# A change to a kernel

A Trainium2 kernel in Tile for eight cores. Each change is traced through the code before it is run; then its result is given, and at the end why.

## The inputs

From the reference program:

~~~python
kernel_name = 'mk_adaln_d1_jaxref_r4_11f3d8'
~~~

The reference program's inputs, by name, type and shape, before any split over the cores:

~~~text
L0_attn_hidden_states: bfloat16 [4, 1024, 512]
L0_attn_q_w: bfloat16 [512, 512]
L0_attn_q_b: bfloat16 [512]
L0_attn_k_w: bfloat16 [32, 512]
L0_attn_k_b: bfloat16 [32]
L0_attn_v_w: bfloat16 [32, 512]
L0_attn_v_b: bfloat16 [32]
L0_attn_o_w: bfloat16 [512, 512]
L0_attn_o_b: bfloat16 [512]
L0_ffn_SU_ug: bfloat16 [512]
L0_ffn_SU_dp: bfloat16 [2048]
L0_ffn_Wscale_ug: bfloat16 [4096]
L0_ffn_Wscale_dp: bfloat16 [512]
L0_ffn_W_up: bfloat16 [2048, 512]
L0_ffn_W_gate: bfloat16 [2048, 512]
L0_ffn_W_down: bfloat16 [512, 2048]
L0_c: bfloat16 [4, 512]
L0_wmod: bfloat16 [512, 3072]
~~~

## The kernel

This version passes the check below.

~~~python
import math
from contextlib import ExitStack
from itertools import chain, islice
import ml_dtypes
import numpy as np
import concourse.bass as bass
from concourse import mybir
from concourse.libnrt import ArmIdentity
from concourse.replica_groups import get_dma_mask_from_physical
BF = mybir.dt.bfloat16
F32 = mybir.dt.float32
AF = mybir.ActivationFunctionType
OP = mybir.AluOpType
AX = mybir.AxisListType
def input_shard_spec():
    ab = ("core_a", "core_b")
    abh = ("core_a", "core_b", "hbm")
    return {
        "L0_attn_hidden_states": (ab, None, None),
        "L0_wmod": (None, abh),
        "L0_ffn_W_up": (abh, None),
        "L0_ffn_W_gate": (abh, None),
        "L0_ffn_W_down": (abh, None),
    }
def _had(n):
    h = np.array([[1.0]])
    while h.shape[0] < n:
        h = np.block([[h, h], [h, -h]])
    return h
def _consts():
    ident = np.eye(128)
    h128 = _had(128)
    a4 = np.zeros((128, 128))
    h4 = _had(4)
    for i in range(32):
        for c in range(4):
            for c2 in range(4):
                a4[i * 4 + c, c2 * 32 + i] = h4[c, c2]
    a16 = np.zeros((128, 128))
    h16 = _had(16)
    for d in range(8):
        for c in range(16):
            for c2 in range(16):
                a16[d * 16 + c, c2 * 8 + d] = h16[c, c2]
    k = np.arange(128)
    tri = (k[:, None] <= k[None, :]).astype(np.float64)
    return np.concatenate([ident, h128, a4, a16, tri], axis=1).astype(ml_dtypes.bfloat16)
def _flags():
    f = np.zeros((2, 128, 4))
    for p in range(2):
        for s in range(4):
            f[p, :, s] = 1.0 if (s % 2 == 1) == (p == 0) else 0.0
    return f.astype(ml_dtypes.bfloat16)
PLACE = {ArmIdentity(k, n=128).logical: ArmIdentity(k, n=128).pa for k in range(128)}
def _route(arm, rank):
    to = PLACE[arm.logical - arm.logical % 8 + rank]
    return to, get_dma_mask_from_physical(arm.pa.phys, to.phys)
def _arrivals(arm):
    first = arm.logical - arm.logical % 8
    return sum(bin(get_dma_mask_from_physical(PLACE[first + r].phys, PLACE[first].phys)).count("1") for r in range(1, 8))
RC_MIN, RC_MAX = 1e-30, 1e20
OWN = ([0, 3, 4, 7], [1, 2, 5, 6])
def kernel(tc, ins, outs):
    nc = tc.nc
    x_in = ins["L0_attn_hidden_states"]
    out = outs[0]
    pid = nc.partition_id()
    par = pid % 2
    cst_d = nc.inline_tensor(_consts(), name="cst_tab")
    flg_d = nc.inline_tensor(_flags(), name="flg_tab")
    with (
        ExitStack() as stack,
        tc.sbuf_pool(name="w", bufs=1) as P,
        tc.sbuf_pool(name="work", bufs=2) as W,
        tc.psum_pool(name="pS", bufs=2) as PS,
        tc.psum_pool(name="pA", bufs=1) as PA,
        tc.psum_pool(name="pM", bufs=3) as PM,
    ):
        slow = []
        def mm(name, dtype=F32, shape=None):
            if slow:
                return PS.tile(shape or [128, 512], dtype, name=name, tag="ps")
            return PM.tile(shape or [128, 512], dtype, name=name, tag="mm")
        cst = P.tile([128, 640], BF, name="cst")
        ident = cst[:, 0:128]
        h128 = cst[:, 128:256]
        a4 = cst[:, 256:384]
        a16 = cst[:, 384:512]
        tri = cst[:, 512:640]
        crow = P.tile([4, 512], BF, name="crow")
        wm = P.tile([128, 4, 384], BF, name="wm")
        xo = P.tile([128, 4, 512], BF, name="xo")
        kvw = P.tile([64, 512], BF, name="kvw")
        qw = P.tile([128, 4, 512], BF, name="qw", tag="t4")
        NR = 65
        rows = P.tile([NR, 128], BF, name="rows")
        vbr = P.tile([1, 32], BF, name="vbr")
        flg = P.tile([128, 4], BF, name="flg")
        raw = P.tile([128, 3, 8, 128], BF, name="raw", tag="t6")
        ow = P.tile([128, 4, 512], BF, name="ow")
        modx = P.tile([128, 8, 8], F32, name="modx")
        wug = [P.tile([128, 8, 2, 4, 128], BF, name=f"wug{h}") for h in range(2)]
        wdn = P.tile([128, 8, 16, 64], BF, name="wdn")
        gat = [P.tile([128, 8, 512], BF, name=f"gat{s}") for s in range(3)]
        gat3 = [P.tile([128, 8, 256], BF, name=f"gat3{c}") for c in range(2)]
        kTt = [P.tile([128, 512], BF, name=f"kT{t}") for t in range(2)]
        vxt = [P.tile([128, 4, 33], BF, name=f"vx{t}") for t in range(2)]
        cc = stack.enter_context(tc.collective(
            replica_groups=[list(range(8))],
            shared_outs=[modx[:], wug[0][:], wug[1][:], wdn[:], kTt[1][:], vxt[1][:]]
            + [g[:] for g in gat + gat3], sems=10))
        stack.enter_context(tc.manual_schedule(engines={
            mybir.EngineType.PE, mybir.EngineType.Activation, mybir.EngineType.DVE,
            mybir.EngineType.Pool, mybir.EngineType.SP}))
        def raw_src(n):
            return ins[n][:, :].flatten().rearrange("(g q p) -> q g p", q=128, p=128)
        for i, w in enumerate(("L0_ffn_W_up", "L0_ffn_W_gate")):
            nc.scalar.dma_start(out=raw[:, i, 0:4, :], in_=raw_src(w)[:, 0:4, :])
        rowsu = P.tile([4, 128], BF, name="rowsu")
        nc.gpsimd.dma_start(out=rowsu[:], in_=ins["L0_ffn_SU_ug"].rearrange("(c p) -> c p", p=128))
        ones = P.tile([128, 128], BF, name="ones")
        nc.vector.memset(ones[:], 1.0)
        warm = P.tile([128, 8], F32, name="warm")
        nc.scalar.activation(warm[:], ones[:, 0:8], AF.Tanh)
        mine_mod = P.tile([128, 8, 8], F32, name="mine_mod")
        nc.vector.memset(mine_mod[:], 0.0)
        vm = P.tile([128, 4, 33], BF, name="vm")
        nc.vector.memset(vxt[0][:, :, 32:33], 1.0)
        mhalf = P.tile([128, 4], F32, name="mhalf")
        nc.vector.memset(mhalf[:], -0.5)
        own_t = [par, 3 - par, par + 4, 7 - par]
        nc.sync.dma_start(out=crow[:], in_=ins["L0_c"][:, :])
        nc.sync.dma_start(out=cst[:], in_=cst_d[:, :])
        for s in range(4):
            nc.sync.dma_start(out=xo[:, s, :], in_=x_in[0, bass.ds(own_t[s] * 128, 128), :])
        nc.sync.dma_start(out=wm[:], in_=ins["L0_wmod"].rearrange("(k p) n -> p k n", p=128))
        nc.sync.dma_start(out=qw[:], in_=ins["L0_attn_q_w"].rearrange("(k p) n -> p k n", p=128))
        nc.sync.dma_start(out=kvw[0:32, :], in_=ins["L0_attn_k_w"][:, :])
        nc.sync.dma_start(out=kvw[32:64, :], in_=ins["L0_attn_v_w"][:, :])
        r0 = 0
        for n, k in (("L0_attn_q_b", 4), ("L0_ffn_SU_ug", 4), ("L0_ffn_SU_dp", 16), ("L0_attn_o_b", 4),
                     ("L0_ffn_Wscale_dp", 4), ("L0_ffn_Wscale_ug", 32)):
            q = nc.sync if k == 32 or n == "L0_ffn_SU_dp" else nc.gpsimd
            q.dma_start(out=rows[r0:r0 + k, :], in_=ins[n].rearrange("(c p) -> c p", p=128))
            r0 += k
        kb_row = ins["L0_attn_k_b"].rearrange("(o n) -> o n", o=1)
        nc.gpsimd.dma_start(out=rows[64:65, :].rearrange("o (g n) -> o g n", g=4),
                            in_=kb_row.unsqueeze(1).to_broadcast([1, 4, 32]))
        nc.sync.dma_start(out=vbr[:], in_=ins["L0_attn_v_b"].rearrange("(o n) -> o n", o=1))
        nc.sync.dma_start(out=ow[:], in_=ins["L0_attn_o_w"].rearrange("(k p) n -> p k n", p=128))
        nc.sync.dma_start(out=flg[:], in_=flg_d[bass.ds(par, 1), :, :].rearrange("o p f -> p (o f)"))
        class LN:
            def __init__(self, n):
                self.n = n
                self.mv = W.tile([128, 4, 2], F32, name="mv", bufs=3)
                self.rs = W.tile([128, 4], F32, name="rs", bufs=3)
                self.nm = W.tile([128, 4], F32, name="nm", bufs=3)
            def stat(self, i, src):
                st = W.tile([128, 6], F32, name="st", bufs=4)
                nc.vector.bn_stats(st[:], src)
                nc.vector.bn_aggr(self.mv[:, i, :], st[:])
            def root(self, a, b):
                ve = W.tile([128, 4], F32, name="ve", bufs=3)
                nc.vector.tensor_scalar(ve[:, a:b], self.mv[:, a:b, 1], 1e-5, 0.0, OP.add, OP.add)
                nc.gpsimd.tensor_tensor(out=self.rs[:, a:b], in0=ve[:, a:b], in1=mhalf[:, a:b], op=OP.pow)
            def neg(self, a, b):
                nc.vector.scalar_tensor_tensor(self.nm[:, a:b], self.mv[:, a:b, 0], -1.0, self.rs[:, a:b],
                                               OP.mult, OP.mult)
            def act(self, i, dst, src):
                nc.scalar.activation(dst, src, AF.Identity, bias=self.nm[:, i:i + 1], scale=self.rs[:, i:i + 1])
            def pool(self, i, dst, src):
                nc.gpsimd.tensor_scalar(dst, src, self.mv[:, i, 0:1], self.rs[:, i:i + 1], OP.subtract, OP.mult)
            def dve(self, i, dst, src):
                nc.vector.tensor_scalar(dst, src, self.mv[:, i, 0:1], self.rs[:, i:i + 1], OP.subtract, OP.mult)
        def heat(n):
            dum = mm("dum")
            for _ in range(n):
                nc.tensor.matmul(dum[:], ones[:], cst[:, 0:512], start=True, stop=True)
        mine_dn = P.tile([128, 16, 64], BF, name="mine_dn")
        mine_ug = [P.tile([128, 2, 4, 128], BF, name=f"mine_ug{h}") for h in range(2)]
        def send_ug(h):
            inc = cc.remote_dma_broadcast_einops(
                wug[h][:].rearrange("p r a c n -> p r (a c n)"), mine_ug[h][:].rearrange("p a c n -> p (a c n)"),
                remote_sem=cc.sems[1 + h], repeat="R p f -> S p R f")
            cc.wait_inc(cc.sems[1 + h], inc, acquire=[wug[h][:]])
        def ug_first(h, p1):
            for i in range(2):
                for g in range(4):
                    nc.tensor.matmul(p1[i][:, g, :], raw[:, i, 4 * h + g, :], a4, start=True, stop=True)
        def ug_copy(p1):
            s1s = []
            for i in range(2):
                s1 = W.tile([128, 4, 4, 32], BF, name="s1")
                nc.scalar.copy(s1[:].rearrange("p c g i -> p g c i"), p1[i].rearrange("p g (c i) -> p g c i", c=4))
                s1s.append(s1)
            return s1s
        def prep_ug(h):
            p1 = [mm("p1", shape=[128, 4, 128])[:] for _ in range(2)]
            ug_first(h, p1)
            yield
            s1s = ug_copy(p1)
            yield
            for i in range(2):
                p2 = mm("p2", shape=[128, 4, 128])
                nc.tensor.matmul(p2[:], h128, s1s[i][:], start=True, stop=True)
                nc.vector.tensor_tensor(out=mine_ug[h][:, i, :, :], in0=p2[:],
                                        in1=sus[:, 0:4].unsqueeze(2).to_broadcast([128, 4, 128]), op=OP.mult)
                if i == 0:
                    yield
            send_ug(h)
            yield
        def prep_dn():
            s1s = []
            for g4 in range(2):
                p1 = mm("p1", shape=[128, 4, 128])
                for g in range(4):
                    nc.tensor.matmul(p1[:, g, :], raw[:, 2, 4 * g4 + g, :], a16, start=True, stop=True)
                s1 = W.tile([128, 4, 128], BF, name="s1")
                nc.vector.tensor_copy(out=s1[:], in_=p1[:])
                s1s.append(s1)
                yield
            for g4 in range(2):
                p3 = mm("p3", shape=[128, 4, 16, 8])
                nc.tensor.matmul(p3[:], h128, s1s[g4][:], start=True, stop=True)
                nc.vector.tensor_tensor(
                    out=mine_dn[:].rearrange("p c (g d) -> p g c d", d=8)[:, 4 * g4:4 * g4 + 4, :, :],
                    in0=p3[:],
                    in1=sus[:, 4:20].unsqueeze(1).unsqueeze(3).to_broadcast([128, 4, 16, 8]), op=OP.mult)
                if g4 == 0:
                    yield
            inc = cc.remote_dma_broadcast_einops(
                wdn[:].rearrange("p r c n -> p r (c n)"), mine_dn[:].rearrange("p c n -> p (c n)"),
                remote_sem=cc.sems[3], repeat="R p f -> S p R f")
            cc.wait_inc(cc.sems[3], inc, acquire=[wdn[:]])
            yield
        qT = P.tile([128, 4, 512], BF, name="qT")
        def xn_t(ss, pts=None):
            pts = pts or [PS.tile([128, 2, 512], BF, name="pth", tag="ps") for _ in range(2)]
            for s in ss:
                for c in range(4):
                    nc.tensor.transpose(pts[c // 2][:, c % 2, 128 * s:128 * s + 128],
                                        xn[:, s, 128 * c:128 * c + 128], ident)
            return pts
        def h_evac(pts, act, c0, c1):
            for ch in range(4):
                dst, src = hT[:, ch, c0:c1], pts[ch // 2][:, ch % 2, c0:c1]
                if (ch < 2) == act:
                    if act:
                        nc.scalar.activation(dst, src, AF.Identity, bias=modc[:, SA + ch:SA + ch + 1],
                                             scale=modc[:, CA + ch:CA + ch + 1])
                    else:
                        nc.vector.tensor_scalar(dst, src, modc[:, CA + ch:CA + ch + 1],
                                                modc[:, SA + ch:SA + ch + 1], OP.mult, OP.add)
        def k_proj():
            pkk = PA.tile([128, 512], F32, name="pkk", tag="pa")
            for c0 in (0, 256):
                cs = slice(c0, c0 + 256)
                for k in range(4):
                    nc.tensor.matmul(pkk[:, cs], kwT[:, k, :, :], hT[:, k, cs], start=(k == 0), stop=(k == 3))
                nc.vector.tensor_scalar(kTt[0][:, cs], pkk[:, cs], cols[:, KB:KB + 1], 0.0, OP.add, OP.add)
                yield
        def to_sibling(sem, pairs):
            for arm in tc.SwitchCoreId([mybir.EngineType.Pool], n=128):
                to, mask = _route(arm, arm.logical % 8 ^ 1)
                for d, a in pairs:
                    cc.remote_dma(d, a, remote_sem=cc.sems[sem], pid=to.pnc, routing_id=to.rid, dma_engine_mask=mask)
                inc = len(pairs) * bin(mask).count("1")
            return inc
        def v_proj():
            pv = mm("pv", shape=[128, 4, 32])
            for s in range(4):
                for k in range(4):
                    nc.tensor.matmul(pv[:, s, :], hT[:, k, 128 * s:128 * s + 128], vwT[:, k, :],
                                     start=(k == 0), stop=(k == 3))
            nc.vector.tensor_tensor(out=vxt[0][:, :, 0:32], in0=pv[:],
                                    in1=vbb[:].unsqueeze(1).to_broadcast([128, 4, 32]), op=OP.add)
        def q_slot(s, share):
            c0 = 128 * s
            pqs = [mm("pq", shape=[128, 2, 128]) for _ in range(2)]
            for f in range(4):
                for k in range(4):
                    nc.tensor.matmul(pqs[f % 2][:, f // 2, :], qwT[:, k, 128 * f:128 * f + 128], hT[:, k, c0:c0 + 128],
                                     start=(k == 0), stop=(k == 3))
            for f in range(4):
                dst, src = qT[:, f, c0:c0 + 128], pqs[f % 2][:, f // 2, :]
                if share and f % 2 == 0:
                    nc.scalar.activation(dst, src, AF.Identity, bias=cols[:, f:f + 1], scale=1.0)
                else:
                    nc.vector.tensor_scalar(dst, src, cols[:, f:f + 1], 0.0, OP.add, OP.add)
        def q_two():
            for f in range(4):
                pq = mm("pq", shape=[128, 256])
                for k in range(4):
                    nc.tensor.matmul(pq[:], qwT[:, k, 128 * f:128 * f + 128], hT[:, k, 256:512],
                                     start=(k == 0), stop=(k == 3))
                nc.vector.tensor_scalar(qT[:, f, 256:512], pq[:], cols[:, f:f + 1], 0.0, OP.add, OP.add)
                yield
        gob = P.tile([128, 512], BF, name="gob")
        gb = P.tile([128, 512], F32, name="gb")
        woT = P.tile([128, 4, 512], BF, name="woT", tag="t4")
        xr = P.tile([128, 4, 512], BF, name="xr")
        def row_bcast(e, dst):
            dgs = []
            for o in range(4):
                dg = W.tile([128, 128], BF, name="dg", bufs=4)
                nc.gpsimd.tensor_scalar(dg[:], ident, brow[:, e, o:o + 1], 0.0, OP.mult, OP.add)
                dgs.append(dg)
            yield
            pb = mm("pb")
            for o in range(4):
                nc.tensor.matmul(pb[:, 128 * o:128 * o + 128], ones[:], dgs[o][:], start=True, stop=True)
            nc.vector.tensor_copy(out=dst[:], in_=pb[:])
            yield
        def xr_steps():
            for s in range(4):
                nc.gpsimd.tensor_tensor(out=xr[:, s, :], in0=xo[:, s, :], in1=gob[:], op=OP.add)
                yield
        def wo_steps():
            for o in range(4):
                nc.gpsimd.tensor_scalar(ow[:, o, :], ow[:, o, :], gates[:, 0, o:o + 1], 0.0, OP.mult, OP.add)
            yield
            for k in range(4):
                pt = mm("pto", BF, [128, 1024])
                for o in range(4):
                    nc.tensor.transpose(pt[:, 128 * o:128 * o + 128], ow[:, o, 128 * k:128 * k + 128], ident)
                nc.vector.tensor_copy(out=woT[:, k, :], in_=pt[:, 0:512])
                yield
        gates = P.tile([128, 2, 4], F32, name="gates")
        sgh = P.tile([128, 16], F32, name="sgh")
        wprod = P.tile([128, 16], F32, name="wprod")
        brow = P.tile([128, 2, 4], F32, name="brow")
        modc = P.tile([128, 24], F32, name="modc")
        SA, CA, GA, SB, CB, GB = (4 * v for v in range(6))
        QB, SUG, SDP, OB, WSD, WSU, WSG, KB = 0, 4, 8, 24, 28, 32, 48, 64
        pcT = mm("pcT", BF, [128, 4, 4])
        for k in range(4):
            nc.tensor.transpose(pcT[:, k, :], crow[:, 128 * k:128 * k + 128], ident[0:4, 0:4])
        cth = P.tile([128, 4, 4], F32, name="cth")
        nc.scalar.activation(cth[:], pcT[:], AF.Tanh, scale=0.5)
        csT = P.tile([128, 4, 4, 2], BF, name="csT")
        nc.vector.scalar_tensor_tensor(csT[:], cth[:].unsqueeze(3).to_broadcast([128, 4, 4, 2]), 1.0,
                                       pcT[:].unsqueeze(3).to_broadcast([128, 4, 4, 2]), OP.add, OP.mult)
        heat(3)
        pe1 = PS.tile([128, 2, 4, 128], F32, name="pe1", tag="ps")
        ug_first(0, [pe1[:, i, :, :] for i in range(2)])
        s1s = ug_copy([pe1[:, i, :, :] for i in range(2)])
        heat(1)
        psu = PA.tile([128, 4], BF, name="psu", tag="pa")
        nc.tensor.transpose(psu[:], rowsu[:], ident[0:4, 0:4])
        sug = P.tile([128, 4], F32, name="sug")
        nc.scalar.activation(sug[:], psu[:], AF.Copy, scale=1.0 / math.sqrt(512.0))
        pe2 = PS.tile([128, 2, 4, 128], F32, name="pe2", tag="ps")
        for i in range(2):
            nc.tensor.matmul(pe2[:, i, :, :], h128, s1s[i][:], start=True, stop=True)
        for i in range(2):
            for c in range(4):
                nc.scalar.activation(mine_ug[0][:, i, c, :], pe2[:, i, c, :], AF.Copy, scale=sug[:, c:c + 1])
        xn = P.tile([128, 4, 512], BF, name="xn", tag="t8a")
        hT = P.tile([128, 4, 512], BF, name="hT", tag="t8b")
        lo = LN(4)
        lo.stat(0, xo[:, 0, :])
        lo.stat(1, xo[:, 1, :])
        lo.root(0, 2)
        lo.stat(2, xo[:, 2, :])
        pmod = mm("pmod", shape=[128, 3, 8])
        for j in range(3):
            for k in range(4):
                nc.tensor.matmul(pmod[:, j, :], wm[:, k, 128 * j:128 * j + 128], csT[:, k, :, :],
                                 start=(k == 0), stop=(k == 3))
        lo.stat(3, xo[:, 3, :])
        nc.vector.tensor_scalar(mine_mod[:, :, 0:3], pmod[:].rearrange("p j s -> p s j"), 0.5, 0.0, OP.mult, OP.add)
        lo.root(2, 4)
        inc = cc.remote_dma_broadcast_einops(modx[:], mine_mod[:], remote_sem=cc.sems[0],
                                             rearrange="R p S f -> S p R f")
        cc.wait_inc(cc.sems[0], inc, acquire=[modx[:]])
        send_ug(0)
        lo.dve(0, xn[:, 0, :], xo[:, 0, :])
        lo.dve(1, xn[:, 1, :], xo[:, 1, :])
        lo.dve(2, xn[:, 2, :], xo[:, 2, :])
        lo.dve(3, xn[:, 3, :], xo[:, 3, :])
        qwT = P.tile([128, 4, 512], BF, name="qwT")
        kwT = P.tile([128, 4, 4, 32], BF, name="kwT")
        vwT = P.tile([128, 4, 32], BF, name="vwT")
        def qw_t(k, act):
            pt = mm("ptq", BF, [128, 1024])
            for o in range(4):
                nc.tensor.transpose(pt[:, 128 * o:128 * o + 128], qw[:, o, 128 * k:128 * k + 128], ident)
            if act:
                nc.scalar.copy(qwT[:, k, :], pt[:, 0:512])
            else:
                nc.vector.tensor_copy(out=qwT[:, k, :], in_=pt[:, 0:512])
        heat(3)
        prow = mm("prow", BF, [128, 1024])
        nc.tensor.transpose(prow[:, 0:NR], rows[:], ident[0:NR, 0:NR])
        cols = P.tile([128, NR], F32, name="cols")
        pvb = PA.tile([128, 32], F32, name="pvb", tag="pa")
        nc.tensor.matmul(pvb[:], ones[0:1, :], vbr[:], start=True, stop=True)
        vbb = P.tile([128, 32], F32, name="vbb")
        nc.vector.tensor_copy(out=cols[:], in_=prow[:, 0:NR])
        nc.vector.tensor_copy(out=vbb[:], in_=pvb[:])
        qw_t(0, True)
        pts = xn_t(range(0, 2))
        qw_t(1, True)
        pk = mm("pk", BF, [128, 1024])
        for k in range(4):
            nc.tensor.transpose(pk[:, 64 * k:64 * k + 64], kvw[:, 128 * k:128 * k + 128], ident[0:64, 0:64])
        pkv = pk[:, 0:256].rearrange("p (k t f) -> p k t f", k=4, t=2)
        nc.scalar.copy(kwT[:], pkv[:, :, 0, :].unsqueeze(2).to_broadcast([128, 4, 4, 32]))
        nc.scalar.copy(vwT[:], pkv[:, :, 1, :])
        xn_t(range(2, 4), pts)
        nc.vector.tensor_copy(out=modc[:].rearrange("p (r j) -> p r j", j=3), in_=modx[:, :, 0:3])
        for v in (CA, CB):
            nc.vector.tensor_scalar(modc[:, v:v + 4], modc[:, v:v + 4], 1.0, 0.0, OP.add, OP.add)
        sus = P.tile([128, 20], F32, name="sus")
        nc.vector.tensor_scalar(sus[:, 0:4], cols[:, SUG:SUG + 4], 1.0 / math.sqrt(512.0), 0.0, OP.mult, OP.add)
        nc.vector.tensor_scalar(sus[:, 4:20], cols[:, SDP:SDP + 16], 1.0 / math.sqrt(2048.0), 0.0, OP.mult, OP.add)
        for c in (0, 256):
            h_evac(pts, True, c, c + 256)
            h_evac(pts, False, c, c + 256)
        qw_t(2, False)
        qw_t(3, False)
        kp = k_proj()
        next(kp)
        G = nc.gpsimd
        for e, v in enumerate((GA, GB)):
            sg = W.tile([128, 4], F32, name="sg4")
            G.tensor_scalar(sg[:], modc[:, v:v + 4], 0.0, 0.0, OP.is_ge, OP.add)
            mg = W.tile([128, 4], F32, name="mg4")
            G.tensor_scalar(mg[:], modc[:, v:v + 4], 0.25, 0.0, OP.max, OP.add)
            ml = W.tile([128, 4], F32, name="ml4")
            G.tensor_scalar(ml[:], modc[:, v:v + 4], -0.25, 0.0, OP.min, OP.add)
            G.tensor_tensor(out=mg[:], in0=mg[:], in1=ml[:], op=OP.subtract)
            G.tensor_tensor(out=mg[:], in0=mg[:], in1=sg[:], op=OP.mult)
            G.tensor_tensor(out=gates[:, e, :], in0=mg[:], in1=ml[:], op=OP.add)
        G.tensor_tensor(out=brow[:, 0, :], in0=gates[:, 0, :], in1=cols[:, OB:OB + 4], op=OP.mult)
        G.tensor_tensor(out=brow[:, 1, :], in0=gates[:, 1, :], in1=cols[:, WSD:WSD + 4], op=OP.mult)
        ug1, pdn, wo = prep_ug(1), prep_dn(), wo_steps()
        ro, rb, xrs = row_bcast(0, gob), row_bcast(1, gb), xr_steps()
        next(ro)
        q_slot(0, True)
        next(kp)
        cc.wait_inc(cc.sems[8], to_sibling(8, [(kTt[1][:], kTt[0][:])]), acquire=[kTt[1][:]])
        next(wo)
        v_proj()
        cc.wait_inc(cc.sems[9], to_sibling(9, [(vxt[1][:], vxt[0][:])]), acquire=[vxt[1][:]])
        q2 = q_two()
        qTs = P.tile([128, 4, 384], BF, name="qTs")
        def swap(a, b):
            for h in (0, 64):
                nc.sync.dma_start(out=qTs[h:h + 64, :, a - 128:b - 128], in_=qT[64 - h:128 - h, :, a:b])
            yield
        def q_one():
            q_slot(1, False)
            yield from swap(128, 256)
            for i, w in enumerate(("L0_ffn_W_up", "L0_ffn_W_gate")):
                nc.sync.dma_start(out=raw[:, i, 4:8, :], in_=raw_src(w)[:, 4:8, :])
            nc.sync.dma_start(out=raw[:, 2, :, :], in_=raw_src("L0_ffn_W_down"))
            yield
        def vms():
            nc.gpsimd.tensor_tensor(out=vm[:], in0=vxt[1][:],
                                    in1=flg[:].unsqueeze(2).to_broadcast([128, 4, 33]), op=OP.mult)
            nc.vector.tensor_scalar(sgh[:], cols[:, WSG:WSG + 16], 0.5, 0.0, OP.mult, OP.add)
            nc.vector.tensor_tensor(out=wprod[:], in0=sgh[:], in1=cols[:, WSU:WSU + 16], op=OP.mult)
            yield
        scale = 1.0 / math.sqrt(32.0)
        t8a = P.tile([128, 2, 4, 512], BF, name="t8a", tag="t8a")
        attn = t8a[:, 0, :, :]
        xn2 = t8a[:, 1, :, :]
        x1 = P.tile([128, 4, 512], BF, name="x1")
        units = [(0, gp, kind, 0) for kind in "ot" for gp in range(2)]
        for s in range(1, 4):
            for gp in range(2):
                units += [(s, gp, "o", s), (s, gp, "t", s)] + [(s, gp, w, j) for j in range(s) for w in "ot"]
        n = len(units)
        avs = {3: [0, 1], 4: [2, 3]}
        for i in range(4, n, 2):
            avs[i + 2] = [i + 1, i]
        avo = [e for i in sorted(avs) for e in avs[i]]
        avpos = {}
        for s in range(4):
            for gp in range(2):
                es = [e for e in avo if units[e][:2] == (s, gp)]
                for e in es:
                    avpos[e] = (e == es[0], e == es[-1])
        ps_of, pt_of, pa_of = {}, {}, {}
        rcs = P.tile([128, 8, 8, 1], F32, name="rcs")
        def qk4(a):
            for i in (a, a + 1):
                ps_of[i] = PS.tile([128, 2, 4, 128], F32, name="ps", tag="ps")
            for i in (a, a + 1):
                s, gp, kind, j = units[i]
                t, kc = int(kind == "t"), 128 * j
                for u in range(2):
                    if s == 0 or i == a:
                        r, q = 64 * gp + 32 * u, qT[:, :, 128 * s:128 * s + 128]
                    else:
                        r, q = 64 * (1 - gp) + 32 * u, qTs[:, :, 128 * (s - 1):128 * s]
                    nc.tensor.matmul(ps_of[i][:, u, :, :], kTt[t][r:r + 32, kc:kc + 128], q[r:r + 32],
                                     start=True, stop=True)
        def ex(i):
            s, gp, kind, j = units[i]
            pT = W.tile([128, 8, 128], BF, name="pT", bufs=7)
            nc.scalar.activation(pT[:], ps_of.pop(i)[:].rearrange("p u f q -> p (u f) q"), AF.Exp, scale=scale)
            if kind == "o" and j == s:
                nc.gpsimd.affine_select(out=pT[:], in_=pT[:], pattern=[[0, 8], [1, 128]], compare_op=OP.is_ge,
                                        fill=0.0, base=0, channel_multiplier=-1)
            pt_of[i] = pT
        def av(i):
            s, gp, kind, j = units[i]
            first, last = avpos[i]
            if first:
                if (s, gp) == (0, 1):
                    pa_of[s, gp] = mm("pa2", shape=[128, 8, 33])
                else:
                    pa_of[s, gp] = PA.tile([128, 8, 33], F32, name="pa", tag="pa")
            pa, pT = pa_of[s, gp], pt_of.pop(i)
            v = vxt[0][:, j, :] if kind == "o" else (vm[:, j, :] if j == s else vxt[1][:, j, :])
            for e in range(8):
                nc.tensor.matmul(pa[:, e, :], pT[:, e, :], v, start=(first and e == 0), stop=(last and e == 7),
                                 skip_group_check=True)
            if last:
                rc = rcs[:, 2 * s + gp, :, :]
                nc.vector.reciprocal(rc, pa[:, :, 32:33])
                for u in range(2):
                    nc.vector.tensor_tensor(
                        out=attn[:, s, :].rearrange("p (f g d) -> p g f d", g=4, d=32)[:, 2 * gp + u],
                        in0=pa[:, 4 * u:4 * u + 4, 0:32],
                        in1=rc[:, 4 * u:4 * u + 4, :].to_broadcast([128, 4, 32]), op=OP.mult)
        good = P.tile([1, 1], mybir.dt.int32, name="good")
        def range_check():
            ge = P.tile([128, 64], F32, name="ge")
            rcf = rcs[:].rearrange("p a b o -> p (a b o)")
            nc.vector.tensor_scalar(ge[:], rcf, RC_MIN, 0.0, OP.is_ge, OP.add)
            nc.vector.scalar_tensor_tensor(ge[:], rcf, RC_MAX, ge[:], OP.is_le, OP.mult)
            cnt = P.tile([128, 1], F32, name="cnt")
            nc.vector.tensor_reduce(out=cnt[:], in_=ge[:], axis=AX.X, op=OP.add)
            cntb = P.tile([128, 1], BF, name="cntb")
            nc.vector.tensor_copy(out=cntb[:], in_=cnt[:])
            yield
            pc = mm("pc")
            nc.tensor.matmul(pc[0:1, 0:1], cntb[:], ones[:, 0:1], start=True, stop=True)
            nc.vector.tensor_copy(out=good[:], in_=pc[0:1, 0:1])
            yield
        def slow_attention():
            cau = P.tile([128, 128], F32, name="cau")
            nc.gpsimd.tensor_scalar(cau[:], ones[:], 0.0, 0.0, OP.mult, OP.add)
            nc.gpsimd.affine_select(out=cau[:], in_=cau[:], pattern=[[-1, 128]], compare_op=OP.is_ge, fill=-1e30,
                                    base=0, channel_multiplier=1)
            flb = P.tile([128, 4], F32, name="flb")
            nc.vector.tensor_scalar(flb[:], flg[:], -1.0, 1e30, OP.add, OP.mult)
            for s in range(4):
                n = 128 * (s + 1)
                for h in range(16):
                    f, r = h // 4, 32 * (h % 4)
                    sc = P.tile([128, 2, 512], F32, name="sc", tag="t6")
                    for t in range(2):
                        px = mm("px")
                        nc.tensor.matmul(px[:, 0:n], qT[r:r + 32, f, 128 * s:128 * s + 128],
                                         kTt[t][r:r + 32, 0:n], start=True, stop=True)
                        if s:
                            nc.vector.tensor_copy(out=sc[:, t, 0:n - 128], in_=px[:, 0:n - 128])
                        if t == 0:
                            nc.vector.tensor_tensor(out=sc[:, 0, n - 128:n], in0=px[:, n - 128:n], in1=cau[:], op=OP.add)
                        else:
                            nc.vector.tensor_scalar(sc[:, 1, n - 128:n], px[:, n - 128:n], flb[:, s:s + 1], 0.0,
                                                    OP.add, OP.add)
                    mx = W.tile([128, 1], F32, name="mx")
                    nc.vector.tensor_reduce(out=mx[:], in_=sc[:, :, 0:n], axis=AX.XY, op=OP.max)
                    nc.vector.tensor_scalar(mx[:], mx[:], -scale, 0.0, OP.mult, OP.add)
                    pq = W.tile([128, 2, 512], BF, name="pq2", bufs=1)
                    nc.scalar.activation(pq[:, :, 0:n], sc[:, :, 0:n], AF.Exp, bias=mx[:], scale=scale)
                    pt = mm("ptx", BF, [128, 8, 128])
                    for j in range(s + 1):
                        for t in range(2):
                            nc.tensor.transpose(pt[:, 4 * t + j, :], pq[:, t, 128 * j:128 * j + 128], ident)
                    pT = W.tile([128, 8, 128], BF, name="pT", bufs=7)
                    for t in range(2):
                        nc.vector.tensor_copy(out=pT[:, 4 * t:4 * t + s + 1, :], in_=pt[:, 4 * t:4 * t + s + 1, :])
                    pa = mm("pax")
                    for j in range(s + 1):
                        for t in range(2):
                            nc.tensor.matmul(pa[:, 0:33], pT[:, 4 * t + j, :], vxt[t][:, j, :],
                                             start=(j == 0 and t == 0), stop=(j == s and t == 1))
                    rx = W.tile([128, 1], F32, name="rx")
                    nc.vector.reciprocal(rx[:], pa[:, 32:33])
                    nc.vector.tensor_scalar(attn[:, s, 32 * h:32 * h + 32], pa[:, 0:32], rx[:], 0.0, OP.mult, OP.add)
        h2Ta = P.tile([128, 2, 4, 256], BF, name="h2Ta")
        def o_steps(s):
            pt = mm("pta", BF, [128, 1024])
            for k in range(4):
                nc.tensor.transpose(pt[:, 128 * k:128 * k + 128], attn[:, s, 128 * k:128 * k + 128], ident)
            aT = W.tile([128, 4, 128], BF, name="aT")
            nc.vector.tensor_copy(out=aT[:].rearrange("p k q -> p (k q)"), in_=pt[:, 0:512])
            yield
            po = mm("po")
            for k in range(4):
                nc.tensor.matmul(po[:], aT[:, k, :], woT[:, k, :], start=(k == 0), stop=(k == 3))
            nc.vector.tensor_tensor(out=x1[:, s, :], in0=po[:], in1=xr[:, s, :], op=OP.add)
            l = LN(1)
            l.stat(0, x1[:, s, :])
            l.root(0, 1)
            yield
            l.dve(0, xn2[:, s, :], x1[:, s, :])
            yield
            pt = mm("pt2", BF, [128, 4, 128])
            for k in range(4):
                nc.tensor.transpose(pt[:, k, :], xn2[:, s, 128 * k:128 * k + 128], ident)
            yield
            for k in range(4):
                nc.vector.tensor_scalar(h2Ta[:, s // 2, k, 128 * (s % 2):128 * (s % 2) + 128], pt[:, k, :],
                                        modc[:, CB + k:CB + k + 1], modc[:, SB + k:SB + k + 1], OP.mult, OP.add)
            yield
        gTa_of, late = [], []
        def gta(half, m, c0, c1):
            if not gTa_of:
                gTa_of.append(P.tile([128, 2, 16, 256], BF, name="gTa"))
            return gTa_of[0][:, half, m, c0:c1]
        def up_steps(half, c0=0, c1=256, ms=range(16)):
            n = c1 - c0
            for mi in ms:
                r, hf = mi % 8, mi // 8
                m = 2 * r + hf
                if late and mi % 5 < 2:
                    pf = PS.tile([128, 2, n], F32, name="pfs", tag="ps")
                else:
                    pf = mm("pf", shape=[128, 2, n])
                for a in (1, 0):
                    for k in range(4):
                        nc.tensor.matmul(pf[:, a, :], wug[hf][:, r, a, k, :], h2Ta[:, half, k, c0:c1],
                                         start=(k == 0), stop=(k == 3))
                th = W.tile([128, n], F32, name="th", bufs=3)
                nc.scalar.activation(th[:], pf[:, 1, :], AF.Tanh, scale=sgh[:, m:m + 1])
                z = W.tile([128, n], BF, name="z", bufs=3)
                nc.vector.scalar_tensor_tensor(z[:], th[:], 1.0, pf[:, 1, :], OP.add, OP.mult)
                nc.vector.scalar_tensor_tensor(gta(half, m, c0, c1), pf[:, 0, :], wprod[:, m:m + 1], z[:],
                                               OP.mult, OP.mult)
                yield
        pd_of = {}
        def down(s):
            if not slow:
                pd_of[s] = mm("pd") if s else PA.tile([128, 512], F32, name="pd0", tag="pa")
            for c in range(16):
                nc.tensor.matmul(pd_of[s][:], gta(s // 2, c, 128 * (s % 2), 128 * (s % 2) + 128), wdn[:, :, c, :],
                                 start=(c == 0), stop=(c == 15))
        def final(s):
            fin = gat[s][:, 0, :]
            nc.vector.tensor_tensor(out=fin, in0=pd_of[s][:], in1=gb[:], op=OP.mult)
            nc.vector.tensor_tensor(out=fin, in0=fin, in1=x1[:, s, :], op=OP.add)
        def store(dst, s, a, b):
            for p in range(2):
                t = OWN[p][s]
                nc.sync.dma_start(
                    out=out[:, 128 * t:128 * t + 128, a:b].rearrange("b p d -> p b d"),
                    in_=dst[:].rearrange("q (b t) d -> q t b d", t=2)[:, p, :, :])
        def gather(sem, parts):
            for arm in tc.SwitchCoreId([mybir.EngineType.Pool, mybir.EngineType.SP], n=128):
                rank = arm.logical % 8
                if rank:
                    to, mask = _route(arm, 0)
                    for dst, *_ in parts:
                        cc.remote_dma(dst[:, rank, :], dst[:, 0, :], remote_sem=cc.sems[sem], pid=to.pnc,
                                      routing_id=to.rid, dma_engine_mask=mask)
                else:
                    cc.wait_inc(cc.sems[sem], len(parts) * _arrivals(arm), acquire=[p[0][:, 1:8, :] for p in parts])
                    for part in parts:
                        store(*part)
        osteps = [o_steps(s) for s in range(4)]
        ups = chain(up_steps(0, 0, 128), up_steps(0, 128, 256), up_steps(1, 0, 128))
        o = osteps
        vmg = vms()
        q1, sw = q_one(), swap(256, 512)
        def hot(k):
            while True:
                heat(k)
                yield
        hs = hot(2)
        plan = {
            0: [q1, q1, ro], 1: [q2, wo], 2: [q2, wo, vmg], 3: [q2, xrs], 4: [q2, sw, wo], 5: [wo, ug1],
            6: [o[0], ug1], 7: [o[0], hs], 8: [ug1, hs], 10: [o[0], ug1], 11: [o[0], o[0], xrs],
            15: [xrs], 16: [o[1]], 17: [o[1]], 20: [o[1]], 21: [o[1], o[1], xrs], 22: [pdn], 23: [pdn],
            24: [pdn], 25: [o[2]], 26: [pdn], 27: [o[2]], 30: [o[2]], 31: [o[2], o[2]], 33: [rb], 35: [rb],
        }
        RATE = {i: 2.4 for i in range(12, n, 2)}
        done = 0
        def fill(rate):
            nonlocal done
            fill.acc += rate
            while fill.acc >= 1:
                done += next(ups, 1) is None
                fill.acc -= 1
        fill.acc = 0.0
        qk4(0)
        for i in range(0, n, 2):
            ex(i)
            ex(i + 1)
            for e in avs.get(i, []):
                av(e)
            for g in plan.get(i, []):
                next(g, None)
            fill(RATE.get(i, 0))
            if i + 2 < n:
                qk4(i + 2)
            for e in avs.get(i + 1, []):
                av(e)
            for g in plan.get(i + 1, []):
                next(g, None)
        for e in avs[n]:
            av(e)
        while done < 32:
            fill(1)
        late.append(True)
        rchk = range_check()
        E = mybir.EngineType
        branchers = (E.PE, E.Activation, E.DVE, E.Pool)
        o3 = osteps[3]
        next(rchk)
        fill(3)
        next(o3)
        down(0)
        next(rchk)
        next(o3)
        fill(2)
        next(o3)
        fill(3)
        next(o3)
        next(o3)
        down(1)
        final(0)
        fast = done - 32
        ok = nc.values_load(good[0:1, 0:1], engines=branchers, min_val=0, max_val=8192,
                            skip_runtime_bounds_check_because="a count of at most 8192 rows; only compared, not an offset")
        with tc.If(ok < 8192, preferred_fallthrough_block=True):
            slow.append(True)
            slow_attention()
            for s in range(4):
                for _ in o_steps(s):
                    pass
            for _ in chain(up_steps(0), islice(up_steps(1, 0, 128), fast)):
                pass
            down(0)
            down(1)
            final(0)
            slow.clear()
        final(1)
        gather(4, [(gat[0], 0, 0, 512), (gat[1], 1, 0, 512)])
        for _ in ups:
            pass
        down(2)
        final(2)
        gather(5, [(gat[2], 2, 0, 512)])
        for _ in up_steps(1, 128, 256):
            pass
        for h in range(2):
            pd = PS.tile([128, 256], F32, name="pdh", tag="ps")
            for c in range(16):
                nc.tensor.matmul(pd[:], gta(1, c, 128, 256), wdn[:, 4 * h:4 * h + 4, c, :],
                                 start=(c == 0), stop=(c == 15))
            fin = gat3[h][:, 0, :]
            nc.vector.tensor_tensor(out=fin, in0=pd[:], in1=gb[:, 256 * h:256 * h + 256], op=OP.mult)
            nc.vector.tensor_tensor(out=fin, in0=fin, in1=x1[:, 3, 256 * h:256 * h + 256], op=OP.add)
            gather(6 + h, [(gat3[h], 3, 256 * h, 256 * h + 256)])
~~~

## The check

Each version is built for the chip and then run in the instruction-level simulator with its race detector on. The run must end, and the outputs must be finite and agree with the reference within bounds. A version can fail by a data race, a semaphore race, a deadlock, NaN or inf, wrong values, a read of memory that it has not written, or a refusal by the build. The simulator fills memory that was never written with NaN and refuses most reads of bytes that still belong to an earlier tile. Tile gives a tile its slot at its first write; tiles of one tag take their slots in the order in which the code first writes them, while other ready work may be reordered; a deadlock over slots is found when the kernel is built.

## Change 1, to the kernel above

~~~diff
--- before.py
+++ after.py
@@ -78,8 +78,6 @@
     ):
         slow = []
         def mm(name, dtype=F32, shape=None):
-            if slow:
-                return PS.tile(shape or [128, 512], dtype, name=name, tag="ps")
             return PM.tile(shape or [128, 512], dtype, name=name, tag="mm")
         cst = P.tile([128, 640], BF, name="cst")
         ident = cst[:, 0:128]
@@ -216,7 +214,7 @@
                 for g in range(4):
                     nc.tensor.matmul(p1[:, g, :], raw[:, 2, 4 * g4 + g, :], a16, start=True, stop=True)
                 s1 = W.tile([128, 4, 128], BF, name="s1")
-                nc.vector.tensor_copy(out=s1[:], in_=p1[:])
+                nc.scalar.copy(s1[:], p1[:])
                 s1s.append(s1)
                 yield
             for g4 in range(2):
@@ -277,11 +275,11 @@
         def q_slot(s, share):
             c0 = 128 * s
             pqs = [mm("pq", shape=[128, 2, 128]) for _ in range(2)]
-            for f in range(4):
+            for f in (0, 2, 1, 3):
                 for k in range(4):
                     nc.tensor.matmul(pqs[f % 2][:, f // 2, :], qwT[:, k, 128 * f:128 * f + 128], hT[:, k, c0:c0 + 128],
                                      start=(k == 0), stop=(k == 3))
-            for f in range(4):
+            for f in (0, 2, 1, 3):
                 dst, src = qT[:, f, c0:c0 + 128], pqs[f % 2][:, f // 2, :]
                 if share and f % 2 == 0:
                     nc.scalar.activation(dst, src, AF.Identity, bias=cols[:, f:f + 1], scale=1.0)
@@ -400,7 +398,7 @@
         nc.vector.tensor_copy(out=vbb[:], in_=pvb[:])
         qw_t(0, True)
         pts = xn_t(range(0, 2))
-        qw_t(1, True)
+        qw_t(1, False)
         pk = mm("pk", BF, [128, 1024])
         for k in range(4):
             nc.tensor.transpose(pk[:, 64 * k:64 * k + 64], kvw[:, 128 * k:128 * k + 128], ident[0:64, 0:64])
@@ -446,7 +444,7 @@
         q2 = q_two()
         qTs = P.tile([128, 4, 384], BF, name="qTs")
         def swap(a, b):
-            for h in (0, 64):
+            for h in (64, 0):
                 nc.sync.dma_start(out=qTs[h:h + 64, :, a - 128:b - 128], in_=qT[64 - h:128 - h, :, a:b])
             yield
         def q_one():
@@ -590,7 +588,10 @@
             for k in range(4):
                 nc.tensor.transpose(pt[:, 128 * k:128 * k + 128], attn[:, s, 128 * k:128 * k + 128], ident)
             aT = W.tile([128, 4, 128], BF, name="aT")
-            nc.vector.tensor_copy(out=aT[:].rearrange("p k q -> p (k q)"), in_=pt[:, 0:512])
+            if s in (1, 2) and not slow:
+                nc.scalar.copy(aT[:].rearrange("p k q -> p (k q)"), pt[:, 0:512])
+            else:
+                nc.vector.tensor_copy(out=aT[:].rearrange("p k q -> p (k q)"), in_=pt[:, 0:512])
             yield
             po = mm("po")
             for k in range(4):
@@ -600,7 +601,7 @@
             l.stat(0, x1[:, s, :])
             l.root(0, 1)
             yield
-            l.dve(0, xn2[:, s, :], x1[:, s, :])
+            (l.pool if s in (1, 2) and not slow else l.dve)(0, xn2[:, s, :], x1[:, s, :])
             yield
             pt = mm("pt2", BF, [128, 4, 128])
             for k in range(4):
@@ -620,7 +621,7 @@
             for mi in ms:
                 r, hf = mi % 8, mi // 8
                 m = 2 * r + hf
-                if late and mi % 5 < 2:
+                if late and not slow and mi % 5 < 2:
                     pf = PS.tile([128, 2, n], F32, name="pfs", tag="ps")
                 else:
                     pf = mm("pf", shape=[128, 2, n])
@@ -634,11 +635,14 @@
                 nc.vector.scalar_tensor_tensor(z[:], th[:], 1.0, pf[:, 1, :], OP.add, OP.mult)
                 nc.vector.scalar_tensor_tensor(gta(half, m, c0, c1), pf[:, 0, :], wprod[:, m:m + 1], z[:],
                                                OP.mult, OP.mult)
-                yield
+                yield n // 128
         pd_of = {}
         def down(s):
             if not slow:
-                pd_of[s] = mm("pd") if s else PA.tile([128, 512], F32, name="pd0", tag="pa")
+                if s == 1:
+                    pd_of[s] = PS.tile([128, 512], F32, name="pd1", tag="ps")
+                else:
+                    pd_of[s] = mm("pd") if s else PA.tile([128, 512], F32, name="pd0", tag="pa")
             for c in range(16):
                 nc.tensor.matmul(pd_of[s][:], gta(s // 2, c, 128 * (s % 2), 128 * (s % 2) + 128), wdn[:, :, c, :],
                                  start=(c == 0), stop=(c == 15))
@@ -665,7 +669,8 @@
                     for part in parts:
                         store(*part)
         osteps = [o_steps(s) for s in range(4)]
-        ups = chain(up_steps(0, 0, 128), up_steps(0, 128, 256), up_steps(1, 0, 128))
+        ups = chain(up_steps(0, 0, 128, range(8)), up_steps(0, 0, 256, range(8, 16)),
+                    up_steps(0, 128, 256, range(8)), up_steps(1, 0, 128))
         o = osteps
         vmg = vms()
         q1, sw = q_one(), swap(256, 512)
@@ -675,10 +680,10 @@
                 yield
         hs = hot(2)
         plan = {
-            0: [q1, q1, ro], 1: [q2, wo], 2: [q2, wo, vmg], 3: [q2, xrs], 4: [q2, sw, wo], 5: [wo, ug1],
-            6: [o[0], ug1], 7: [o[0], hs], 8: [ug1, hs], 10: [o[0], ug1], 11: [o[0], o[0], xrs],
-            15: [xrs], 16: [o[1]], 17: [o[1]], 20: [o[1]], 21: [o[1], o[1], xrs], 22: [pdn], 23: [pdn],
-            24: [pdn], 25: [o[2]], 26: [pdn], 27: [o[2]], 30: [o[2]], 31: [o[2], o[2]], 33: [rb], 35: [rb],
+            0: [q1, q1, ro], 1: [q2, wo], 2: [q2, wo, vmg], 3: [q2, xrs], 4: [q2, sw, wo], 5: [wo],
+            6: [o[0]], 7: [o[0], ug1], 8: [ug1, hs], 10: [o[0], ug1], 9: [ug1, xrs], 11: [o[0], o[0]],
+            13: [o[1]], 14: [o[1]], 15: [o[1], xrs], 17: [o[1], o[1]], 20: [pdn], 21: [xrs], 22: [pdn],
+            24: [pdn], 25: [o[2]], 26: [pdn], 27: [o[2]], 28: [o[2]], 30: [rb], 31: [o[2], o[2]], 34: [rb],
         }
         RATE = {i: 2.4 for i in range(12, n, 2)}
         done = 0
@@ -686,8 +691,9 @@
             nonlocal done
             fill.acc += rate
             while fill.acc >= 1:
-                done += next(ups, 1) is None
-                fill.acc -= 1
+                w = next(ups, 0)
+                done += w
+                fill.acc -= w or 1
         fill.acc = 0.0
         qk4(0)
         for i in range(0, n, 2):
@@ -719,13 +725,12 @@
         down(0)
         next(rchk)
         next(o3)
-        fill(2)
+        fill(1)
         next(o3)
-        fill(3)
+        fill(4)
         next(o3)
         next(o3)
         down(1)
-        final(0)
         fast = done - 32
         ok = nc.values_load(good[0:1, 0:1], engines=branchers, min_val=0, max_val=8192,
                             skip_runtime_bounds_check_because="a count of at most 8192 rows; only compared, not an offset")
@@ -739,8 +744,8 @@
                 pass
             down(0)
             down(1)
-            final(0)
             slow.clear()
+        final(0)
         final(1)
         gather(4, [(gat[0], 0, 0, 512), (gat[1], 1, 0, 512)])
         for _ in ups:
~~~

### Trace

1. Hunks in order:
 - `mm` always draws from PM, tag "mm".
 - `prep_dn` evacuates `p1` with `nc.scalar.copy`.
 - `q_slot` visits f as 0, 2, 1, 3.
 - `qw_t(1, False)` moves that copy to VectorE.
 - `swap` visits h as 64, 0.
 - `o_steps` uses ScalarE for `aT` and Pool for `xn2` when s is 1 or 2 outside the slow path.
 - `up_steps` avoids PS when slow and yields `n // 128`.
 - `down(1)` moves from PM to PS, tag "ps".
 - `ups` gets four parts, one of them 256 columns wide.
 - `plan` is reshuffled, and `fill` counts weights.
 - `final(0)` moves behind the If.

2. PSUM room. PS has 2 slots of [128,2,4,128] F32 = 4 KiB, so 4 banks. PA takes 1 bank and PM 3, a total of 8. `pd1` [128,512] F32 is 2 KiB and fits a PS slot. A `pf` of [128,2,256] F32 is 2 KiB, exactly one PM bank. No tag grows: `th` and `z` at n=256 already existed through the slow `up_steps(0)`.

3. Do the If's PM tiles wait on a slot that is held beyond the If? Before the If, PM serves `pc`, `po`, `pt`, `pt2` and `pf`, each read inside its own step or the next one. `pd0` sits in PA and `pd1` in PS, both read only by `final`, after the If. Inside, one head uses `px` twice, then `ptx`, then `pax`. Each is consumed before a fourth is needed, so 3 slots cycle. The slow `up_steps` has `late and not slow`, so it never asks for PS. All 3 PM slots are free to the block.

4. `final(0)` behind the If. On the fast path `down(0)` wrote `pd_of[0]` in PA. On the slow path `if not slow` skips the allocation and the same tile is rewritten, its first matmul having `start=(c == 0)`. Either way `final(0)` reads the latest. No later "pa" tile is first written, so the slot stays valid. `final(0)` and `final(1)` still precede `gather(4, ...)`, which reads `gat[0][:, 0, :]`. `pd1` leaves PS at `final(1)`, before `for _ in ups` asks for "pfs" tiles. Even before that release the second PS slot would be free.

5. Does the weighted count match `fast`? Part weights are 8·1, 8·2, 8·1 and 16·1, so 32 ends exactly where `up_steps(1, 0, 128)` begins. `fast = done - 32` is thus the number of its steps taken. The attention loop gives 14 × 2.4 = 33.6, so `done` is about 33. Afterwards come 3+1+4 = 8, about 41, below 48. `islice(..., fast)` repeats about 9 steps, and the rest remain in `ups`. An exhausted `ups` would give w=0, and `w or 1` still lowers the accumulator, so the loop ends.

6. Does the 256-wide part read `h2Ta` before row block 1 is written? At i=12 acc 2.4 gives 2 steps, at 14 acc 2.8 gives 2, and at 16 acc 3.2 gives 3, making 7. At 18 acc 2.6 gives the eighth narrow step, then the first wide one (acc 1.6 to -0.4). It reads `h2Ta[:, 0, k, 0:256]`. `o[1]` appears at 13, 14, 15, 17, 17: five steps, the fifth writing `h2Ta[:, 0, k, 128:256]` at 17. That is in the iteration before 18, so the bytes exist. The wide part also reads `wug[1]`, whose send is `ug1`'s fourth step.

7. `ug1` appears at 7, 8, 9, 10: first matmuls, copy, p2 for i=0, then p2 for i=1 with `send_ug(1)` and its `wait_inc`, acquiring `wug[1]`. Its first reader is at 18. The two `p1` tiles are held from plan 7 to plan 8, and nothing on PM is written between, since `avs[8]` uses PA. `hs` at 8 comes after the copies.

8. The other generators.
 - `o[1]` at 13 needs attn of s=1: units 4 to 11, the last averaged by `avs[12] = [11, 10]`, earlier in iteration 12.
 - `o[2]` at 25, 27, 28, 31, 31 needs units 12 to 23; `avs[24] = [23, 22]` comes first. Its `h2Ta` block is done at 31. `up_steps(1, 0, 128)` begins no earlier than 32 units, at i=38 (31.2 through i=36).
 - `xrs` at 3, 9, 15, 21 gives rows 0 to 3. Row 1 is needed at 14, row 2 at 27, row 3 by `o3`.
 - `wo` keeps 1, 2, 4, 5, before `po` at 7.
 - `pdn` at 20, 22, 24, 26 gives its four steps. Its two "s1" tiles fill the 2 slots, and `ug1`'s were read by 10.
 - `rb` at 30 and 34 writes `gb` before `final`.

9. New engines and operands. ScalarE reads PSUM and writes SBUF for `s1` and `aT`, which the Trainium skill's PSUM page lists as legal for ScalarE. `l.pool` reads `x1`, `mv` and `rs` and writes `xn2`, all SBUF, so the ban on GpSimd touching PSUM is not met. `rs` comes from Pool's own `pow` on the same partitions. The GPSIMD page warns that a read of partitions that a different core wrote can be stale across consecutive Pool instructions; here core k reads what core k wrote, and `rs` too is a tracked tile. `mv` and `x1` come from VectorE as tracked tiles. The arithmetic equals `dve`'s (subtract, mult, F32 scalars).

10. Could the moved work close a wait cycle? At 13 the ACT queue holds ex(12), ex(13), two tanh, then the `aT` copy. PE's `qk4(14)` precedes the transposes and needs PS slots freed by ex(12) and ex(13), which lie earlier on ACT. At 28 Pool's `xn2` follows `send_ug` and `pdn`'s send, whose sources are VectorE products already issued. `qw_t(1, False)` stands before VectorE's wait on `modx`, and needs only PE transposes of `qw`. Every edge points backward in program order.

11. `q_slot` order: pqs[0] takes f=0 and 2, pqs[1] takes 1 and 3, as before. Each group ends before the next `start` in its bank. In `swap` the two halves write disjoint partitions of `qTs`, so order is free.

12. Weighing. No fault was found. The riskiest new access is the wide step's read of `h2Ta` columns 128:256 at i=18, closed by `17: [o[1], o[1]]`. Next is PM inside the If, closed by `pd1` living in PS. The forecast is a pass.

Verdict before the run: it passes the check (chance of passing: 88 in 100).

### Result

The version passed the check.

## Why change 1 passed

A near version read memory that it had not written, or went out of bounds:

~~~text
concourse.bass_interp.WorkerFailure: Worker process crashed during simulation: 2 (exit code 1), 6 (exit code 1), 7 (exit code 1), 8 (exit code 1)
Worker 2 raised RuntimeError: Attempt to read data for sbuf tensor h2Ta_706 (id: 85) accessed memory that's partially uninitialized
(The other workers' errors are in this exception's `raised`, and on stderr.)
~~~

From that version to this one:

~~~diff
--- before.py
+++ after.py
@@ -682,6 +682,6 @@
         plan = {
             0: [q1, q1, ro], 1: [q2, wo], 2: [q2, wo, vmg], 3: [q2, xrs], 4: [q2, sw, wo], 5: [wo],
-            6: [o[0]], 7: [o[0], ug1], 8: [ug1, hs], 9: [ug1], 10: [o[0], ug1], 11: [o[0], o[0], xrs],
-            15: [xrs], 16: [o[1]], 17: [o[1]], 18: [o[1]], 20: [pdn], 21: [o[1], o[1], xrs], 22: [pdn],
+            6: [o[0]], 7: [o[0], ug1], 8: [ug1, hs], 10: [o[0], ug1], 9: [ug1, xrs], 11: [o[0], o[0]],
+            13: [o[1]], 14: [o[1]], 15: [o[1], xrs], 17: [o[1], o[1]], 20: [pdn], 21: [xrs], 22: [pdn],
             24: [pdn], 25: [o[2]], 26: [pdn], 27: [o[2]], 28: [o[2]], 30: [rb], 31: [o[2], o[2]], 34: [rb],
         }
~~~

The riskiest access is the first 256-wide step of `up_steps(0, 0, 256, range(8, 16))`. It reads `h2Ta[:, 0, k, 0:256]`, and before the If columns 128:256 are written only by the fifth step of `o[1]`.

With 2.4 per even trip from 12, `fill` runs 2, 2 and 3 narrow steps at 12, 14 and 16. At 18 the accumulator is 2.6: it runs the eighth narrow step, then the first wide one. The five `o[1]` entries stand at 13, 14, 15, 17 and 17. Plan 17 runs at the end of trip 16, so the columns are written before trip 18 reads them. `17: [o[1], o[1]]` is the line that holds.

In the near version `o[1]` stands at 16, 17, 18, 21 and 21. Its fifth step falls in trip 20, after the wide step of trip 18. Columns 0:128 were already written, by `o[0]` at 11. That fits "h2Ta_706 … partially uninitialized". The message names the tensor and not the reading instruction. In the code only the matmuls of `up_steps` read `h2Ta`, and the narrow steps traced before trip 20's `o[1]` entries read only columns 0:128, so the reader is a wide step's matmul. The two versions differ only in `plan`.

The deciding rule is the check's stated one against reading unwritten memory: program order must put the write first, because Tile orders a read only after writes already traced. The order comes from the code.

On a chip. No chip run of this version is shown, and a pass in the simulator leaves that open.

The trace in hindsight. The forecast was right. Step 6 decided it: it ran the accumulator by hand, placed the first wide read at 18 and the fifth `o[1]` step at 17, and the near version broke exactly that order. Recounts agree: 40 units, 14 × 2.4 = 33.6, `done` 33 after the loop and 41 after the three late fills, so `fast` is 9. The pass settles step 10's doubt about a wait cycle when the kernel is built. It does not by itself show that the If's slow arm ran, so step 4 on that arm rests on the code.

To carry over. When a software-pipelined plan widens a consumer step, recount the trip of its first wide read and check that the producer's last step for the added columns is traced in an earlier plan entry.
